# A change to a kernel

A Trainium2 kernel in Tile for eight cores. Each change is traced through the code before it is run; then its result is given, and at the end why.

## The inputs

From the reference program:

~~~python
kernel_name = 'mk_macaron_d1_jaxref_r8_c379bd'
~~~

The reference program's inputs, by name, type and shape, before any split over the cores:

~~~text
L0_attn_x: bfloat16 [8, 256, 128]
L0_attn_qkv_w: bfloat16 [384, 128]
L0_attn_proj_w: bfloat16 [128, 128]
L0_attn_proj_b: bfloat16 [128]
L0_attn_slopes: bfloat16 [16]
L0_ffn_router_w: bfloat16 [128, 8]
L0_ffn_w1: bfloat16 [8, 128, 352]
L0_ffn_v1: bfloat16 [8, 128, 352]
L0_ffn_w2: bfloat16 [8, 352, 128]
L0_ffn_bias: bfloat16 [128]
~~~

## The kernel

This version passes the check below.

~~~python
import numpy as np
import ml_dtypes
import concourse.bass as bass
import concourse.tile as tile
from concourse import mybir
F32 = mybir.dt.float32
F16 = mybir.dt.float16
BF = mybir.dt.bfloat16
U32 = mybir.dt.uint32
ACT = mybir.ActivationFunctionType
ALU = mybir.AluOpType
AX = mybir.AxisListType
NCORE = 8
N = 256
C = 128
H = 16
HD = 8
E = 8
F = 352
NCH = E * F // 128
def input_shard_spec():
    return {"L0_attn_x": (("core_a", "core_b", "hbm"), None, None)}
def _const_bf16():
    ident = np.eye(128, dtype=np.float32)
    sel = np.zeros((4, 128, 128), np.float32)
    selr = np.zeros((4, 128, 128), np.float32)
    for g in range(4):
        for j in range(4):
            for d in range(HD):
                h = 4 * g + j
                sel[g, h * HD + d, 32 * j + d] = 1.0
                if d < 4:
                    selr[g, h * HD + d + 4, 32 * j + d] = -1.0
                else:
                    selr[g, h * HD + d - 4, 32 * j + d] = 1.0
    j_ = np.arange(128)[:, None]
    n_ = np.arange(128)[None, :]
    d_qk = np.minimum(n_ - j_, 0).astype(np.float32)
    d_kq = np.minimum(j_ - n_, 0).astype(np.float32)
    aug_s = np.zeros((128, 2, N), np.float32)
    aug_c = np.zeros((128, 2, N), np.float32)
    pos = np.arange(N)
    late = (pos >= 128).astype(np.float32)
    early = 1.0 - late
    for j in range(4):
        aug_s[32 * j + 8, 0] = late
        aug_c[32 * j + 8, 1] = pos * early
        aug_c[32 * j + 9, 0] = -pos * late
        aug_s[32 * j + 9, 1] = early
        aug_c[32 * j + 10, 1] = -1.0
    esel = np.zeros((128, 128), np.float32)
    for p in range(128):
        esel[p // 16, p] = 1.0
    parts = [ident] + list(sel) + list(selr) + [d_qk, d_kq, aug_s.reshape(128, 512), aug_c.reshape(128, 512), esel]
    return np.concatenate(parts, axis=1).astype(ml_dtypes.bfloat16)
def _const_trig():
    inv = 1.0 / 10000.0 ** (np.arange(0, HD, 2, dtype=np.float32) / HD)
    fr = np.arange(N, dtype=np.float32)[:, None] * inv[None, :]
    cos = np.cos(fr).T
    sin = np.sin(fr).T
    rows = np.arange(128) % 4
    sc = HD ** -0.5
    t = np.stack([cos[rows] * sc, cos[rows], sin[rows] * sc, sin[rows]], axis=1)
    return np.ascontiguousarray(t.reshape(128, 4 * N)).astype(np.float32)
def kernel(tc, ins, outs):
    nc = tc.nc
    out = outs[0]
    x_in = ins["L0_attn_x"]
    cb_np = _const_bf16()
    cb_d = nc.inline_tensor(cb_np, name="cb_tab")
    trig_d = nc.inline_tensor(_const_trig(), name="trig_tab")
    with tc.sbuf_pool(name="w", bufs=1) as wp, tc.sbuf_pool(name="s", bufs=2) as sp, \
         tc.psum_pool(name="pu", bufs=2) as pu, tc.psum_pool(name="pv", bufs=2) as pv, \
         tc.psum_pool(name="py", bufs=1) as py:
        xb = wp.tile([128, 2, C], BF, name="xb")
        nc.sync.dma_start(out=xb[:], in_=x_in[0].rearrange("(i p) d -> p i d", p=128))
        cb = wp.tile([128, cb_np.shape[1]], BF, name="cb")
        nc.scalar.dma_start(out=cb[:], in_=cb_d[:, :])
        w1 = wp.tile([128, E * F], BF, name="w1")
        v1 = wp.tile([128, E * F], BF, name="v1")
        w2 = wp.tile([128, NCH, C], BF, name="w2")
        rw = wp.tile([128, E], BF, name="rw")
        nc.gpsimd.dma_start(out=rw[:], in_=ins["L0_ffn_router_w"][:, :])
        nc.sync.dma_start(out=w1[:].rearrange("d (e f) -> d e f", e=E), in_=ins["L0_ffn_w1"].rearrange("e d f -> d e f"))
        nc.sync.dma_start(out=v1[:].rearrange("d (e f) -> d e f", e=E), in_=ins["L0_ffn_v1"].rearrange("e d f -> d e f"))
        nc.sync.dma_start(out=w2[:], in_=ins["L0_ffn_w2"].rearrange("e f d -> (e f) d").rearrange("(p c) d -> p c d", c=NCH))
        qw = wp.tile([128, 3, C], BF, name="qw")
        nc.scalar.dma_start(out=qw[:], in_=ins["L0_attn_qkv_w"].rearrange("(t p) c -> p t c", p=128))
        pw = wp.tile([128, C], BF, name="pw")
        nc.scalar.dma_start(out=pw[:], in_=ins["L0_attn_proj_w"][:, :])
        rows = wp.tile([1, 2, C], BF, name="rows")
        nc.gpsimd.dma_start(out=rows[:, 0, :], in_=ins["L0_ffn_bias"][None, :])
        nc.gpsimd.dma_start(out=rows[:, 1, :], in_=ins["L0_attn_proj_b"][None, :])
        slp = wp.tile([128, H], BF, name="slp")
        nc.gpsimd.dma_start(out=slp[:], in_=ins["L0_attn_slopes"][None, :].broadcast_to([128, H]))
        slg = wp.tile([128, 4], BF, name="slg")
        for j in range(4):
            nc.gpsimd.dma_start(
                out=slg[32 * j:32 * j + 32, :],
                in_=ins["L0_attn_slopes"].rearrange("(g j) -> j g", j=4)[j:j + 1, :].broadcast_to([32, 4]),
                allow_slow_non_contiguous=True)
        trig = wp.tile([128, 4 * N], F32, name="trig")
        nc.sync.dma_start(out=trig[:], in_=trig_d[:, :])
        o = 0
        ident = cb[:, 0:128]
        sel = [cb[:, 128 + 128 * g:256 + 128 * g] for g in range(4)]
        selr = [cb[:, 640 + 128 * g:768 + 128 * g] for g in range(4)]
        d_qk = cb[:, 1152:1280]
        d_kq = cb[:, 1280:1408]
        aug_s = cb[:, 1408:1920]
        aug_c = cb[:, 1920:2432]
        esel_b = cb[0:8, 2432:2560]
        id16 = wp.tile([128, 128], F16, name="id16")
        nc.vector.tensor_copy(out=id16[:], in_=ident)
        esel = wp.tile([8, 128], F16, name="esel")
        nc.vector.tensor_copy(out=esel[:], in_=esel_b)
        mhalf = wp.tile([128, 2], F32, name="mhalf")
        nc.gpsimd.memset(mhalf[:], -0.5)
        econst = wp.tile([128, 2 * E], F32, name="econst")
        nc.gpsimd.memset(econst[:], float(np.e))
        ones = wp.tile([1, 128], BF, name="ones")
        nc.gpsimd.memset(ones[:], 1.0)
        iot = wp.tile([128, 2, E], F32, name="iot")
        nc.gpsimd.iota(iot[:], pattern=[[0, 2], [1, E]], base=0, channel_multiplier=0, allow_small_or_imprecise_dtypes=True)
        hb = wp.tile([1, C], BF, name="hb")
        nc.scalar.mul(out=hb[:], in_=rows[:, 0, :], mul=0.5)
        xf = wp.tile([128, 2, C], F32, name="xf")
        nc.vector.tensor_copy(out=xf[:], in_=xb[:])
        sl8 = wp.tile([128, H], F32, name="sl8")
        nc.gpsimd.tensor_scalar(out=sl8[:], in0=slp[:], scalar1=8.0, scalar2=None, op0=ALU.mult)
        sg8 = wp.tile([128, 4], F32, name="sg8")
        nc.gpsimd.tensor_scalar(out=sg8[:], in0=slg[:], scalar1=8.0, scalar2=None, op0=ALU.mult)
        sI = wp.tile([128, H, 128], BF, name="sI")
        augs = [wp.tile([128, 512], BF, name=f"aug{g}") for g in range(4)]
        def attn_consts():
            for h in range(H):
                nc.gpsimd.tensor_scalar(out=sI[:, h, :], in0=ident, scalar1=sl8[:, h:h + 1], scalar2=None, op0=ALU.mult)
            for g in range(4):
                nc.vector.scalar_tensor_tensor(out=augs[g][:], in0=aug_s, scalar=sg8[:, g:g + 1], in1=aug_c, op0=ALU.mult, op1=ALU.add)
        wT = wp.tile([128, 4, 128], BF, name="wT")
        def weight_transposes():
            ps = pv.tile([128, 4, 128], BF, tag="v", name="wt_ps")
            for t in range(3):
                nc.tensor.transpose(out=ps[:, t, :], in_=qw[:, t, :], identity=ident)
            nc.tensor.transpose(out=ps[:, 3, :], in_=pw[:], identity=ident)
            nc.vector.tensor_copy(out=wT[:], in_=ps[:])
        def layernorm_T(xt, dst):
            st = sp.tile([128, 2, 6], F32, tag="st", name="st")
            mv = sp.tile([128, 2, 2], F32, tag="mv", name="mv")
            rstd = sp.tile([128, 2], F32, tag="rstd", name="rstd")
            xn = sp.tile([128, 2, C], F16, tag="xn", name="xn")
            for i in range(2):
                nc.vector.bn_stats(out=st[:, i, :], in_=xt[:, i, :])
                nc.vector.bn_aggr(out=mv[:, i, :], in_=st[:, i, :])
            ve = sp.tile([128, 2], F32, tag="ve", name="ve")
            nc.vector.tensor_scalar(out=ve[:], in0=mv[:, :, 1], scalar1=1e-5, scalar2=None, op0=ALU.add)
            nc.gpsimd.tensor_tensor(out=rstd[:], in0=ve[:], in1=mhalf[:], op=ALU.pow)
            ps = pv.tile([128, 2, 128], F16, tag="v", name="lnT")
            for i in range(2):
                nc.vector.tensor_scalar(out=xn[:, i, :], in0=xt[:, i, :], scalar1=mv[:, i, 0:1], scalar2=rstd[:, i:i + 1],
                                        op0=ALU.subtract, op1=ALU.mult)
                nc.tensor.transpose(out=ps[:, i, :], in_=xn[:, i, :], identity=id16[:])
            nc.vector.tensor_copy(out=dst[:].rearrange("p (i t) -> p i t", i=2), in_=ps[:])
        def router(xnT, G):
            lg_ps = pv.tile([128, 2, E], F32, tag="v", name="lg_ps")
            for i in range(2):
                nc.tensor.matmul(out=lg_ps[:, i, :], lhsT=xnT[:, i * 128:(i + 1) * 128], rhs=rw[:], start=(i == 0), stop=(i == 1),
                                 skip_group_check=True)
            lg = sp.tile([128, 2, E], F32, tag="lg", name="lg")
            nc.vector.tensor_copy(out=lg[:], in_=lg_ps[:])
            mx = sp.tile([128, 2, 8], F32, tag="mx", name="mx")
            ix = sp.tile([128, 2, 8], U32, tag="ix", name="ix")
            for i in range(2):
                nc.vector.max(out=mx[:, i, :], in_=lg[:, i, :])
                nc.vector.max_index(out=ix[:, i, :], in_max=mx[:, i, :], in_values=lg[:, i, :])
            z = sp.tile([128, 2, E], F32, tag="z", name="z")
            nc.vector.tensor_tensor(out=z[:], in0=lg[:], in1=mx[:, :, 0:1].broadcast_to([128, 2, E]), op=ALU.subtract)
            ez = sp.tile([128, 2, E], F32, tag="ez", name="ez")
            nc.gpsimd.tensor_tensor(out=ez[:].rearrange("p a b -> p (a b)"), in0=econst[:], in1=z[:].rearrange("p a b -> p (a b)"), op=ALU.pow)
            sm = sp.tile([128, 2], F32, tag="sm", name="sm")
            nc.vector.tensor_reduce(out=sm[:], in_=ez[:], axis=AX.X, op=ALU.add)
            rs = sp.tile([128, 2], F32, tag="rs", name="rs")
            nc.vector.reciprocal(out=rs[:], in_=sm[:])
            ixf = sp.tile([128, 2, 2], F32, tag="ixf", name="ixf")
            nc.vector.tensor_copy(out=ixf[:], in_=ix[:, :, 0:2])
            mk = sp.tile([128, 2, E], F32, tag="mk", name="mk")
            mk2 = sp.tile([128, 2, E], F32, tag="mk2", name="mk2")
            nc.vector.tensor_tensor(out=mk[:], in0=iot[:], in1=ixf[:, :, 0:1].broadcast_to([128, 2, E]), op=ALU.is_equal)
            nc.vector.tensor_tensor(out=mk2[:], in0=iot[:], in1=ixf[:, :, 1:2].broadcast_to([128, 2, E]), op=ALU.is_equal)
            nc.vector.tensor_tensor(out=mk[:], in0=mk[:], in1=mk2[:], op=ALU.add)
            ga = sp.tile([128, 2, E], F32, tag="ga", name="ga")
            nc.vector.tensor_tensor(out=ga[:], in0=ez[:], in1=rs[:].rearrange("p (a o) -> p a o", o=1).broadcast_to([128, 2, E]), op=ALU.mult)
            gt = sp.tile([128, 2, E], F16, tag="gt", name="gt")
            nc.vector.scalar_tensor_tensor(out=gt[:], in0=ga[:], scalar=0.5, in1=mk[:], op0=ALU.mult, op1=ALU.mult)
            gT_ps = pv.tile([8, 2, 128], F16, tag="v", name="gT_ps")
            for i in range(2):
                nc.tensor.transpose(out=gT_ps[:, i, :], in_=gt[:, i, :], identity=id16[:])
            gT = sp.tile([8, 2, 128], F16, tag="gT", name="gT")
            nc.vector.tensor_copy(out=gT[:], in_=gT_ps[:])
            G_ps = pv.tile([128, N], F32, tag="v", name="G_ps")
            nc.tensor.matmul(out=G_ps[:], lhsT=esel[:], rhs=gT[:].rearrange("e i t -> e (i t)"), start=True, stop=True)
            nc.vector.tensor_copy(out=G[:], in_=G_ps[:])
        def ffn(xt, dst):
            xnT = sp.tile([128, N], F16, tag="xnT", name="xnT")
            layernorm_T(xt, xnT)
            G = sp.tile([128, N], BF, tag="G", name="G")
            y = [py.tile([128, 512], F32, tag=f"y{i}", name=f"y{i}") for i in range(2)]
            for i in range(2):
                nc.tensor.matmul(out=y[i][:, 0:C], lhsT=ones[:], rhs=hb[:], start=True, stop=False)
            router(xnT, G)
            blocks = [(b, min(4, NCH - b)) for b in range(0, NCH, 4)]
            hs = []
            for c0, n in blocks:
                u = pu.tile([128, 4, N], F32, tag="u", name="u")
                for k in range(n):
                    nc.tensor.matmul(out=u[:, k, :], lhsT=w1[:, c0 + k::NCH], rhs=xnT[:], start=(k % 2 == 0), stop=True, skip_group_check=True)
                g = sp.tile([128, 4, N], BF, tag="g", name="g", bufs=3)
                nc.scalar.activation(out=g[:, 0:n, :], in_=u[:, 0:n, :], func=ACT.Gelu)
                t = sp.tile([128, 4, N], BF, tag="t", name="t", bufs=3)
                h = sp.tile([128, 4, N], BF, tag="h", name="h", bufs=3)
                for k0 in range(0, n, 2):
                    v = pv.tile([128, 2, N], F32, tag="v", name="v")
                    for k in range(2):
                        nc.tensor.matmul(out=v[:, k, :], lhsT=v1[:, c0 + k0 + k::NCH], rhs=xnT[:], start=(k == 0), stop=True, skip_group_check=True)
                    nc.vector.tensor_tensor(out=t[:, k0:k0 + 2, :], in0=v[:], in1=g[:, k0:k0 + 2, :], op=ALU.mult)
                    eng = nc.gpsimd if k0 == 0 else nc.vector
                    eng.tensor_tensor(out=h[:, k0:k0 + 2, :], in0=t[:, k0:k0 + 2, :],
                                      in1=G[:].rearrange("p (o t) -> p o t", o=1).broadcast_to([128, 2, N]), op=ALU.mult)
                for k in range(n):
                    for i in range(2):
                        nc.tensor.matmul(out=y[i][:, 0:C], lhsT=h[:, k, i * 128:(i + 1) * 128], rhs=w2[:, c0 + k, :],
                                         start=False, stop=(c0 + k == NCH - 1))
            for i in range(2):
                nc.vector.tensor_tensor(out=dst[:, i, :], in0=y[i][:, 0:C], in1=xt[:, i, :], op=ALU.add)
        def attention(xt, dst):
            xnT = sp.tile([128, N], F16, tag="xnT", name="xnT")
            layernorm_T(xt, xnT)
            qk_ps = pv.tile([128, 2, N], F32, tag="v", name="qk_ps")
            for t in range(2):
                nc.tensor.matmul(out=qk_ps[:, t, :], lhsT=wT[:, t, :], rhs=xnT[:], start=(t == 0), stop=True, skip_group_check=True)
            A = sp.tile([128, 512], BF, tag="A", name="A")
            B = sp.tile([128, 512], BF, tag="B", name="B")
            qkf = qk_ps[:].rearrange("p a b -> p (a b)")
            nc.vector.tensor_tensor(out=A[:], in0=qkf, in1=trig[:, 0:512], op=ALU.mult)
            nc.vector.tensor_tensor(out=B[:], in0=qkf, in1=trig[:, 512:1024], op=ALU.mult)
            v_ps = pv.tile([128, 2, C], F32, tag="v", name="v_ps")
            for i in range(2):
                nc.tensor.matmul(out=v_ps[:, i, :], lhsT=xnT[:, i * 128:(i + 1) * 128], rhs=wT[:, 2, :], start=(i == 0), stop=True, skip_group_check=True)
            V = sp.tile([128, 2, H, HD + 1], BF, tag="V", name="V")
            nc.gpsimd.memset(V[:, :, :, HD:HD + 1], 1.0)
            nc.scalar.copy(out=V[:, :, :, 0:HD], in_=v_ps[:].rearrange("p i (h d) -> p i h d", d=HD))
            O_ps = py.tile([128, 2, H, HD + 1], F32, tag="y0", name="O_ps")
            first = [True]
            for g in range(4):
                qk_g_ps = pv.tile([128, 512], F32, tag="v", name="qk_g_ps")
                nc.tensor.matmul(out=qk_g_ps[:], lhsT=sel[g], rhs=A[:], start=True, stop=False)
                nc.tensor.matmul(out=qk_g_ps[:], lhsT=selr[g], rhs=B[:], start=False, stop=True)
                qk = sp.tile([128, 512], BF, tag="qk", name="qk")
                nc.vector.tensor_tensor(out=qk[:], in0=qk_g_ps[:], in1=augs[g][:], op=ALU.add)
                M = sp.tile([128, 2, 128], BF, tag="M", name="M")
                nc.gpsimd.memset(M[:], 0.0)
                Mv = M[:].rearrange("p i (j r) -> p j i r", r=32)
                S = [pu.tile([128, 2, 2, 256], F32, tag="u", name="S") for _ in range(2)]
                for i in range(2):
                    for j in range(4):
                        nc.tensor.matmul(out=S[j // 2][:, j % 2, i, :], lhsT=qk[32 * j:32 * j + 32, i * 128:(i + 1) * 128],
                                         rhs=qk[32 * j:32 * j + 32, 256:512], start=(i == 0), stop=False, skip_group_check=True)
                for j in range(4):
                    for i in range(2):
                        nc.tensor.matmul(out=S[j // 2][:, j % 2, i, i * 128:(i + 1) * 128], lhsT=sI[:, 4 * g + j, :], rhs=d_qk,
                                         start=False, stop=True, skip_group_check=True)
                for jj in range(2):
                    nc.vector.tensor_reduce(out=Mv[:, 2 * jj:2 * jj + 2, :, 10], in_=S[jj][:], axis=AX.X, op=ALU.max)
                Mt = pv.tile([128, 2, 128], BF, tag="v", name="Mt")
                for i in range(2):
                    nc.tensor.transpose(out=Mt[:, i, :], in_=M[:, i, :], identity=ident)
                q2 = sp.tile([128, N], BF, tag="q2", name="q2")
                nc.vector.tensor_tensor(out=q2[:], in0=Mt[:].rearrange("p i t -> p (i t)"), in1=qk[:, 0:256], op=ALU.add)
                T = [pu.tile([128, 2, 2, 256], F32, tag="u", name="T") for _ in range(2)]
                for i in range(2):
                    for j in range(4):
                        nc.tensor.matmul(out=T[j // 2][:, j % 2, i, :], lhsT=qk[32 * j:32 * j + 32, 256 + i * 128:256 + (i + 1) * 128],
                                         rhs=q2[32 * j:32 * j + 32, :], start=(i == 0), stop=False, skip_group_check=True)
                for j in range(4):
                    for i in range(2):
                        nc.tensor.matmul(out=T[j // 2][:, j % 2, i, i * 128:(i + 1) * 128], lhsT=sI[:, 4 * g + j, :], rhs=d_kq,
                                         start=False, stop=True, skip_group_check=True)
                P = sp.tile([128, 4, 2, 256], BF, tag="P", name="P")
                for jj in range(2):
                    nc.scalar.activation(out=P[:, 2 * jj:2 * jj + 2, :, :], in_=T[jj][:], func=ACT.Exp)
                for j in range(4):
                    h = 4 * g + j
                    for i in range(2):
                        for kt in range(2):
                            nc.tensor.matmul(out=O_ps[:, i, h, :], lhsT=P[:, j, kt, i * 128:(i + 1) * 128], rhs=V[:, kt, h, :],
                                             start=first[0], stop=(kt == 1), skip_group_check=True)
                            first[0] = False
            rec = sp.tile([128, 2, H, 1], F32, tag="rec", name="rec")
            nc.vector.reciprocal(out=rec[:], in_=O_ps[:, :, :, HD:HD + 1])
            On = sp.tile([128, 2, C], BF, tag="On", name="On")
            nc.vector.tensor_tensor(out=On[:].rearrange("p i (h d) -> p i h d", d=HD), in0=O_ps[:, :, :, 0:HD],
                                    in1=rec[:].broadcast_to([128, 2, H, HD]), op=ALU.mult)
            OT_ps = pv.tile([128, 2, 128], BF, tag="v", name="OT_ps")
            for i in range(2):
                nc.tensor.transpose(out=OT_ps[:, i, :], in_=On[:, i, :], identity=ident)
            OT = sp.tile([128, 2, 128], BF, tag="OT", name="OT")
            nc.vector.tensor_copy(out=OT[:], in_=OT_ps[:])
            pr = py.tile([128, 2, C], F32, tag="y1", name="pr")
            for i in range(2):
                nc.tensor.matmul(out=pr[:, i, :], lhsT=OT[:, i, :], rhs=wT[:, 3, :], start=(i == 0), stop=False, skip_group_check=True)
                nc.tensor.matmul(out=pr[:, i, :], lhsT=ones[:], rhs=rows[:, 1, :], start=False, stop=True, skip_group_check=True)
            nc.vector.tensor_tensor(out=dst[:], in0=pr[:], in1=xt[:], op=ALU.add)
        x1 = wp.tile([128, 2, C], F32, name="x1")
        x2 = wp.tile([128, 2, C], F32, name="x2")
        mine = wp.tile([128, 2, C], BF, name="mine")
        every = wp.tile([128, NCORE, 2, C], BF, name="every")
        ffn(xf, x1)
        attn_consts()
        weight_transposes()
        attention(x1, x2)
        ffn(x2, mine)
        with tc.collective(replica_groups=[list(range(NCORE))], shared_outs=[every[:]], sems=1) as cc:
            (recv,) = cc.sems
            cc.remote_dma_broadcast_einops(every[:].rearrange("p r i d -> p r (i d)"), mine[:].rearrange("p i d -> p (i d)"),
                                           remote_sem=recv, repeat="R p f -> S p R f")
            cc.wait_inc(recv, 16, acquire=[every[:]])
        nc.sync.dma_start(out=out.rearrange("r (i p) d -> p r i d", p=128), in_=every[:])
~~~

## The check

Each version is built for the chip and then run in the instruction-level simulator with its race detector on. The run must end, and the outputs must be finite and agree with the reference within bounds. A version can fail by a data race, a semaphore race, a deadlock, NaN or inf, wrong values, a read of memory that it has not written, or a refusal by the build. The simulator fills memory that was never written with NaN and refuses most reads of bytes that still belong to an earlier tile. Tile gives a tile its slot at its first write; tiles of one tag take their slots in the order in which the code first writes them, while other ready work may be reordered; a deadlock over slots is found when the kernel is built.

## Change 1, to the kernel above

~~~diff
--- before.py
+++ after.py
@@ -68,26 +68,31 @@
     x_in = ins["L0_attn_x"]
     cb_np = _const_bf16()
     cb_d = nc.inline_tensor(cb_np, name="cb_tab")
+    c16_np = np.zeros((128, 256), np.float16)
+    c16_np[:, 0:128] = np.eye(128)
+    for p in range(128):
+        c16_np[p // 16, 128 + p] = 1.0
+    c16_d = nc.inline_tensor(c16_np, name="c16_tab")
     trig_d = nc.inline_tensor(_const_trig(), name="trig_tab")
     with tc.sbuf_pool(name="w", bufs=1) as wp, tc.sbuf_pool(name="s", bufs=2) as sp, \
          tc.psum_pool(name="pu", bufs=2) as pu, tc.psum_pool(name="pv", bufs=2) as pv, \
          tc.psum_pool(name="py", bufs=1) as py:
         xb = wp.tile([128, 2, C], BF, name="xb")
         nc.sync.dma_start(out=xb[:], in_=x_in[0].rearrange("(i p) d -> p i d", p=128))
-        cb = wp.tile([128, cb_np.shape[1]], BF, name="cb")
-        nc.scalar.dma_start(out=cb[:], in_=cb_d[:, :])
+        c16 = wp.tile([128, 256], F16, name="c16")
+        nc.scalar.dma_start(out=c16[:], in_=c16_d[:, :])
         w1 = wp.tile([128, E * F], BF, name="w1")
         v1 = wp.tile([128, E * F], BF, name="v1")
         w2 = wp.tile([128, NCH, C], BF, name="w2")
         rw = wp.tile([128, E], BF, name="rw")
-        nc.gpsimd.dma_start(out=rw[:], in_=ins["L0_ffn_router_w"][:, :])
         nc.sync.dma_start(out=w1[:].rearrange("d (e f) -> d e f", e=E), in_=ins["L0_ffn_w1"].rearrange("e d f -> d e f"))
+        nc.scalar.dma_start(out=rw[:], in_=ins["L0_ffn_router_w"][:, :])
         nc.sync.dma_start(out=v1[:].rearrange("d (e f) -> d e f", e=E), in_=ins["L0_ffn_v1"].rearrange("e d f -> d e f"))
         nc.sync.dma_start(out=w2[:], in_=ins["L0_ffn_w2"].rearrange("e f d -> (e f) d").rearrange("(p c) d -> p c d", c=NCH))
         qw = wp.tile([128, 3, C], BF, name="qw")
-        nc.scalar.dma_start(out=qw[:], in_=ins["L0_attn_qkv_w"].rearrange("(t p) c -> p t c", p=128))
+        nc.sync.dma_start(out=qw[:], in_=ins["L0_attn_qkv_w"].rearrange("(t p) c -> p t c", p=128))
         pw = wp.tile([128, C], BF, name="pw")
-        nc.scalar.dma_start(out=pw[:], in_=ins["L0_attn_proj_w"][:, :])
+        nc.sync.dma_start(out=pw[:], in_=ins["L0_attn_proj_w"][:, :])
         rows = wp.tile([1, 2, C], BF, name="rows")
         nc.gpsimd.dma_start(out=rows[:, 0, :], in_=ins["L0_ffn_bias"][None, :])
         nc.gpsimd.dma_start(out=rows[:, 1, :], in_=ins["L0_attn_proj_b"][None, :])
@@ -99,9 +104,10 @@
                 out=slg[32 * j:32 * j + 32, :],
                 in_=ins["L0_attn_slopes"].rearrange("(g j) -> j g", j=4)[j:j + 1, :].broadcast_to([32, 4]),
                 allow_slow_non_contiguous=True)
+        cb = wp.tile([128, cb_np.shape[1]], BF, name="cb")
+        nc.sync.dma_start(out=cb[:], in_=cb_d[:, :])
         trig = wp.tile([128, 4 * N], F32, name="trig")
         nc.sync.dma_start(out=trig[:], in_=trig_d[:, :])
-        o = 0
         ident = cb[:, 0:128]
         sel = [cb[:, 128 + 128 * g:256 + 128 * g] for g in range(4)]
         selr = [cb[:, 640 + 128 * g:768 + 128 * g] for g in range(4)]
@@ -109,23 +115,23 @@
         d_kq = cb[:, 1280:1408]
         aug_s = cb[:, 1408:1920]
         aug_c = cb[:, 1920:2432]
-        esel_b = cb[0:8, 2432:2560]
-        id16 = wp.tile([128, 128], F16, name="id16")
-        nc.vector.tensor_copy(out=id16[:], in_=ident)
-        esel = wp.tile([8, 128], F16, name="esel")
-        nc.vector.tensor_copy(out=esel[:], in_=esel_b)
-        mhalf = wp.tile([128, 2], F32, name="mhalf")
-        nc.gpsimd.memset(mhalf[:], -0.5)
-        econst = wp.tile([128, 2 * E], F32, name="econst")
-        nc.gpsimd.memset(econst[:], float(np.e))
+        id16 = c16[:, 0:128]
+        esel = c16[0:8, 128:256]
+        nc.scalar.preload_act_table_set("natural_log_exp_and_others")
+        junk = wp.tile([128, 512], BF, name="junk")
+        nc.vector.memset(junk[:], 0.0)
         ones = wp.tile([1, 128], BF, name="ones")
-        nc.gpsimd.memset(ones[:], 1.0)
+        nc.vector.memset(ones[:], 1.0)
+        epsc = wp.tile([128, 1], F32, name="epsc")
+        nc.vector.memset(epsc[:], 1e-5)
         iot = wp.tile([128, 2, E], F32, name="iot")
         nc.gpsimd.iota(iot[:], pattern=[[0, 2], [1, E]], base=0, channel_multiplier=0, allow_small_or_imprecise_dtypes=True)
         hb = wp.tile([1, C], BF, name="hb")
-        nc.scalar.mul(out=hb[:], in_=rows[:, 0, :], mul=0.5)
-        xf = wp.tile([128, 2, C], F32, name="xf")
-        nc.vector.tensor_copy(out=xf[:], in_=xb[:])
+        nc.gpsimd.tensor_scalar(out=hb[:], in0=rows[:, 0, :], scalar1=0.5, scalar2=None, op0=ALU.mult)
+        def warm(k, n=512):
+            wt = pv.tile([128, 512], F32, tag="v", name="warm")
+            for _ in range(k):
+                nc.tensor.matmul(out=wt[:, 0:n], lhsT=junk[:, 0:128], rhs=junk[:, 0:n], start=True, stop=True)
         sl8 = wp.tile([128, H], F32, name="sl8")
         nc.gpsimd.tensor_scalar(out=sl8[:], in0=slp[:], scalar1=8.0, scalar2=None, op0=ALU.mult)
         sg8 = wp.tile([128, 4], F32, name="sg8")
@@ -152,16 +158,16 @@
             for i in range(2):
                 nc.vector.bn_stats(out=st[:, i, :], in_=xt[:, i, :])
                 nc.vector.bn_aggr(out=mv[:, i, :], in_=st[:, i, :])
-            ve = sp.tile([128, 2], F32, tag="ve", name="ve")
-            nc.vector.tensor_scalar(out=ve[:], in0=mv[:, :, 1], scalar1=1e-5, scalar2=None, op0=ALU.add)
-            nc.gpsimd.tensor_tensor(out=rstd[:], in0=ve[:], in1=mhalf[:], op=ALU.pow)
+            lnv = sp.tile([128, 2], F32, tag="lnv", name="lnv")
+            nc.scalar.activation(out=lnv[:], in_=mv[:, :, 1], func=ACT.Ln, bias=epsc[:])
+            nc.scalar.activation(out=rstd[:], in_=lnv[:], func=ACT.Exp, scale=-0.5)
             ps = pv.tile([128, 2, 128], F16, tag="v", name="lnT")
             for i in range(2):
                 nc.vector.tensor_scalar(out=xn[:, i, :], in0=xt[:, i, :], scalar1=mv[:, i, 0:1], scalar2=rstd[:, i:i + 1],
                                         op0=ALU.subtract, op1=ALU.mult)
-                nc.tensor.transpose(out=ps[:, i, :], in_=xn[:, i, :], identity=id16[:])
+                nc.tensor.transpose(out=ps[:, i, :], in_=xn[:, i, :], identity=id16)
             nc.vector.tensor_copy(out=dst[:].rearrange("p (i t) -> p i t", i=2), in_=ps[:])
-        def router(xnT, G):
+        def router(xnT):
             lg_ps = pv.tile([128, 2, E], F32, tag="v", name="lg_ps")
             for i in range(2):
                 nc.tensor.matmul(out=lg_ps[:, i, :], lhsT=xnT[:, i * 128:(i + 1) * 128], rhs=rw[:], start=(i == 0), stop=(i == 1),
@@ -175,8 +181,14 @@
                 nc.vector.max_index(out=ix[:, i, :], in_max=mx[:, i, :], in_values=lg[:, i, :])
             z = sp.tile([128, 2, E], F32, tag="z", name="z")
             nc.vector.tensor_tensor(out=z[:], in0=lg[:], in1=mx[:, :, 0:1].broadcast_to([128, 2, E]), op=ALU.subtract)
+            th = sp.tile([128, 2, E], F32, tag="th", name="th")
+            nc.scalar.activation(out=th[:], in_=z[:], func=ACT.Tanh, scale=0.5)
+            den = sp.tile([128, 2, E], F32, tag="den", name="den")
+            nc.vector.tensor_scalar(out=den[:], in0=th[:], scalar1=-1.0, scalar2=1.0, op0=ALU.mult, op1=ALU.add)
+            rden = sp.tile([128, 2, E], F32, tag="rden", name="rden")
+            nc.vector.reciprocal(out=rden[:], in_=den[:])
             ez = sp.tile([128, 2, E], F32, tag="ez", name="ez")
-            nc.gpsimd.tensor_tensor(out=ez[:].rearrange("p a b -> p (a b)"), in0=econst[:], in1=z[:].rearrange("p a b -> p (a b)"), op=ALU.pow)
+            nc.vector.scalar_tensor_tensor(out=ez[:], in0=th[:], scalar=1.0, in1=rden[:], op0=ALU.add, op1=ALU.mult)
             sm = sp.tile([128, 2], F32, tag="sm", name="sm")
             nc.vector.tensor_reduce(out=sm[:], in_=ez[:], axis=AX.X, op=ALU.add)
             rs = sp.tile([128, 2], F32, tag="rs", name="rs")
@@ -192,44 +204,85 @@
             nc.vector.tensor_tensor(out=ga[:], in0=ez[:], in1=rs[:].rearrange("p (a o) -> p a o", o=1).broadcast_to([128, 2, E]), op=ALU.mult)
             gt = sp.tile([128, 2, E], F16, tag="gt", name="gt")
             nc.vector.scalar_tensor_tensor(out=gt[:], in0=ga[:], scalar=0.5, in1=mk[:], op0=ALU.mult, op1=ALU.mult)
+            return gt
+        def gate_bcast(gt, G):
             gT_ps = pv.tile([8, 2, 128], F16, tag="v", name="gT_ps")
             for i in range(2):
-                nc.tensor.transpose(out=gT_ps[:, i, :], in_=gt[:, i, :], identity=id16[:])
+                nc.tensor.transpose(out=gT_ps[:, i, :], in_=gt[:, i, :], identity=id16)
             gT = sp.tile([8, 2, 128], F16, tag="gT", name="gT")
             nc.vector.tensor_copy(out=gT[:], in_=gT_ps[:])
             G_ps = pv.tile([128, N], F32, tag="v", name="G_ps")
-            nc.tensor.matmul(out=G_ps[:], lhsT=esel[:], rhs=gT[:].rearrange("e i t -> e (i t)"), start=True, stop=True)
+            nc.tensor.matmul(out=G_ps[:], lhsT=esel, rhs=gT[:].rearrange("e i t -> e (i t)"), start=True, stop=True)
             nc.vector.tensor_copy(out=G[:], in_=G_ps[:])
         def ffn(xt, dst):
             xnT = sp.tile([128, N], F16, tag="xnT", name="xnT")
             layernorm_T(xt, xnT)
+            nc.scalar.preload_act_table_set("gelu_and_others")
             G = sp.tile([128, N], BF, tag="G", name="G")
-            y = [py.tile([128, 512], F32, tag=f"y{i}", name=f"y{i}") for i in range(2)]
-            for i in range(2):
-                nc.tensor.matmul(out=y[i][:, 0:C], lhsT=ones[:], rhs=hb[:], start=True, stop=False)
-            router(xnT, G)
+            Gb = G[:].rearrange("p (o t) -> p o t", o=1).broadcast_to([128, 2, N])
+            gt = router(xnT)
             blocks = [(b, min(4, NCH - b)) for b in range(0, NCH, 4)]
-            hs = []
-            for c0, n in blocks:
+            nb = len(blocks)
+            y = [None, None]
+            gs = [None] * nb
+            hs = [None] * nb
+            def u_stage(s):
+                c0, n = blocks[s]
                 u = pu.tile([128, 4, N], F32, tag="u", name="u")
                 for k in range(n):
                     nc.tensor.matmul(out=u[:, k, :], lhsT=w1[:, c0 + k::NCH], rhs=xnT[:], start=(k % 2 == 0), stop=True, skip_group_check=True)
-                g = sp.tile([128, 4, N], BF, tag="g", name="g", bufs=3)
+                g = sp.tile([128, 4, N], BF, tag="g", name="g", bufs=4)
                 nc.scalar.activation(out=g[:, 0:n, :], in_=u[:, 0:n, :], func=ACT.Gelu)
-                t = sp.tile([128, 4, N], BF, tag="t", name="t", bufs=3)
-                h = sp.tile([128, 4, N], BF, tag="h", name="h", bufs=3)
+                gs[s] = g
+            def v_stage(s):
+                c0, n = blocks[s]
+                g = gs[s]
+                t = sp.tile([128, 4, N], BF, tag="t", name="t", bufs=4)
+                h = sp.tile([128, 4, N], BF, tag="h", name="h", bufs=4)
+                hs[s] = h
                 for k0 in range(0, n, 2):
                     v = pv.tile([128, 2, N], F32, tag="v", name="v")
                     for k in range(2):
                         nc.tensor.matmul(out=v[:, k, :], lhsT=v1[:, c0 + k0 + k::NCH], rhs=xnT[:], start=(k == 0), stop=True, skip_group_check=True)
-                    nc.vector.tensor_tensor(out=t[:, k0:k0 + 2, :], in0=v[:], in1=g[:, k0:k0 + 2, :], op=ALU.mult)
-                    eng = nc.gpsimd if k0 == 0 else nc.vector
-                    eng.tensor_tensor(out=h[:, k0:k0 + 2, :], in0=t[:, k0:k0 + 2, :],
-                                      in1=G[:].rearrange("p (o t) -> p o t", o=1).broadcast_to([128, 2, N]), op=ALU.mult)
+                    if k0 == 2 and s in (1, 2, 3):
+                        vb = sp.tile([128, 2, N], BF, tag="vb", name="vb", bufs=3)
+                        nc.scalar.copy(out=vb[:], in_=v[:])
+                        nc.vector.tensor_tensor(out=t[:, k0:k0 + 2, :], in0=vb[:], in1=g[:, k0:k0 + 2, :], op=ALU.mult)
+                    else:
+                        nc.vector.tensor_tensor(out=t[:, k0:k0 + 2, :], in0=v[:], in1=g[:, k0:k0 + 2, :], op=ALU.mult)
+                    eng = nc.gpsimd if k0 == 0 and s < nb - 1 else nc.vector
+                    eng.tensor_tensor(out=h[:, k0:k0 + 2, :], in0=t[:, k0:k0 + 2, :], in1=Gb, op=ALU.mult)
+            def y_stage(s):
+                c0, n = blocks[s]
+                if s == 0:
+                    for i in range(2):
+                        y[i] = py.tile([128, 512], F32, tag=f"y{i}", name=f"y{i}")
                 for k in range(n):
                     for i in range(2):
-                        nc.tensor.matmul(out=y[i][:, 0:C], lhsT=h[:, k, i * 128:(i + 1) * 128], rhs=w2[:, c0 + k, :],
-                                         start=False, stop=(c0 + k == NCH - 1))
+                        nc.tensor.matmul(out=y[i][:, 0:C], lhsT=hs[s][:, k, i * 128:(i + 1) * 128], rhs=w2[:, c0 + k, :],
+                                         start=(s == 0 and k == 0), stop=(c0 + k == NCH - 1))
+                if s == 0:
+                    for i in range(2):
+                        nc.tensor.matmul(out=y[i][:, 0:C], lhsT=ones[:], rhs=hb[:], start=False, stop=False)
+            u_stage(0)
+            u_stage(1)
+            v_stage(0)
+            u_stage(2)
+            v_stage(1)
+            gate_bcast(gt, G)
+            u_stage(3)
+            y_stage(0)
+            v_stage(2)
+            u_stage(4)
+            y_stage(1)
+            v_stage(3)
+            u_stage(5)
+            y_stage(2)
+            v_stage(4)
+            y_stage(3)
+            v_stage(5)
+            y_stage(4)
+            y_stage(5)
             for i in range(2):
                 nc.vector.tensor_tensor(out=dst[:, i, :], in0=y[i][:, 0:C], in1=xt[:, i, :], op=ALU.add)
         def attention(xt, dst):
@@ -314,11 +367,13 @@
         x2 = wp.tile([128, 2, C], F32, name="x2")
         mine = wp.tile([128, 2, C], BF, name="mine")
         every = wp.tile([128, NCORE, 2, C], BF, name="every")
-        ffn(xf, x1)
-        attn_consts()
-        weight_transposes()
-        attention(x1, x2)
-        ffn(x2, mine)
+        with tc.manual_schedule(engines={mybir.EngineType.PE, mybir.EngineType.Activation}):
+            warm(8)
+            ffn(xb, x1)
+            weight_transposes()
+            attn_consts()
+            attention(x1, x2)
+            ffn(x2, mine)
         with tc.collective(replica_groups=[list(range(NCORE))], shared_outs=[every[:]], sems=1) as cc:
             (recv,) = cc.sems
             cc.remote_dma_broadcast_einops(every[:].rearrange("p r i d -> p r (i d)"), mine[:].rearrange("p i d -> p (i d)"),
~~~

### Trace

1. Hunks, in order.
 - Constants: `c16` [128,256] F16 replaces `id16` and `esel`; `cb` is loaded later; `rw`, `qw` and `pw` change queue.
 - `mhalf`, `econst` and `xf` go. `junk`, `epsc` and `warm` (tag `v`) come; `hb` moves to GpSimd; table preloads appear.
 - `layernorm_T`: Ln then Exp replace the pow, with new tag `lnv`.
 - `router`: Tanh, `den`, `rden` and `ez` replace the pow; the function now returns `gt`.
 - `gate_bcast` is split out and writes `G` (tags `gT`, `v`, `G`).
 - `ffn`: `u_stage`, `v_stage` and `y_stage` are called in a skewed order; `g`, `t` and `h` have 4 bufs, `vb` has 3; the bias matmul follows y's first block.
 - The body is wrapped in `manual_schedule` for PE and Activation, and `xb` goes into the first `ffn`.

2. Constants. Who writes the bytes under the names `id16` and `esel`? `nc.scalar.dma_start(out=c16[:], in_=c16_d[:, :])` fills all 256 columns. Columns 0..127 are the identity. Row p // 16 of columns 128..255 gets 1.0 at column 128+p, so rows 0..7 hold 16 ones each, and `c16[0:8, 128:256]` is [8,128], as the old `esel` was. Both names are already access patterns, and their uses dropped `[:]` accordingly. `cb` is written by its DMA before `ident` is read in `weight_transposes` and `attn_consts`. `rw` is written before the router's matmul. These reads are covered.

3. Layernorm. `epsc` is memset to 1e-5, so Ln gives ln(var + 1e-5), and Exp with scale -0.5 gives its inverse root. `mhalf` and `ve` have no remaining reader. `xt` may now be the bf16 `xb`, which `bn_stats`, `tensor_scalar` and the final add take as a stream; the Trainium skill's VectorE page says compute is FP32 internally. The pointer scalars `mv` and `rstd` are both F32, so they share a dtype.

4. Router arithmetic. Is (1+tanh(z/2))/(1-tanh(z/2)) equal to e^z? Yes. Since z is at most 0, th lies in [-1, 0] and den in [1, 2], so no division by zero arises. For the maximum, z = 0 gives ez = 1; for very negative z the result is 0. The sum is at least 1, so `rs` is finite. `econst` has no remaining reader.

5. PSUM space. `u`, `S` and `T` tiles are 4 x 256 x 4 = 4096 bytes, two banks; two bufs make four. `v` tiles are at most 2048 bytes; two bufs make two. `y0` and `y1` take one each. The total is 8 banks, and `warm`, 512 fp32, fits one bank under tag `v`. All 8 warm matmuls use `start=True` and read `junk`, which was memset.

6. y accumulation. Could the bias be lost? For y[i], `start=(s == 0 and k == 0)` is true once, at s = 0, k = 0. The bias matmul, `start=False`, comes after k = 3 of stage 0 and adds to columns 0..127. y[0] and y[1] are separate banks, so neither start clears the other's bits. The final `stop` comes at chunk 21. The sum is complete.

7. Slots of the skewed loop. `blocks` starts at 0, 4, 8, 12, 16, 20 with n = 4,4,4,4,4,2, so nb = 6. `g` for stage 4 needs the slot of stage 0, whose readers in `v_stage(0)` precede it in the code; stage 5 needs stage 1's, likewise. `h` for stage 4 needs `hs[0]`, read by `y_stage(0)` earlier in the code. `vb` is written at s = 1, 2, 3, one per stage, in three slots. The two `u` slots are freed by each stage's Gelu. No slot cycle shows here.

8. The gate. Who writes `G` before its first read? `ffn` creates it with `G = sp.tile([128, N], BF, tag="G", name="G")`, which writes nothing, and `Gb` is a broadcast view of it. The only writer is the last line of `gate_bcast`: `nc.vector.tensor_copy(out=G[:], in_=G_ps[:])`. In the old code that copy sat at the end of `router(xnT, G)`, before any block. Now the calls run:
   - `u_stage(0)`, `u_stage(1)`
   - `v_stage(0)`
   - `u_stage(2)`, `v_stage(1)`
   - `gate_bcast(gt, G)`

   `v_stage(0)` issues `eng.tensor_tensor(out=h[:, k0:k0 + 2, :], in0=t[:, k0:k0 + 2, :], in1=Gb, op=ALU.mult)` twice, for k0 = 0 on GpSimd and k0 = 2 on VectorE. `v_stage(1)` does the same. Four multiplies therefore read `G` ahead of its sole write in the code.

9. Can that order be mended by scheduling? Dependencies are recorded as each instruction is traced. At the trace of these four multiplies no write of `G` exists, so no read-after-write edge on the copy can be formed. When the copy is traced, the earlier readers make it a write-after-read: it must come after them. Thus reordering cannot bring the copy in front. Listing only PE and Activation in `manual_schedule` changes nothing, since the multiplies and the copy are on GpSimd and VectorE, and the edge goes the wrong way. No memset or other write to `G` appears anywhere.

10. What the first read meets. In the first `ffn`, tag `G` has two bufs and this is its first tile; the tile gets a slot only at its first write, yet `Gb` is read earlier. Its 512 bytes per partition are unwritten for this tile, and have no slot of its own at that point. If bytes were read anyway, they would be NaN fill and would pass into `h`, then `y`. The read itself comes before that spread. Stages 2 to 5 call `v_stage` after `gate_bcast`, so their reads are in order; stages 0 and 1 are the fault, in both `ffn` calls.

11. Remaining places. `attn_consts` after `weight_transposes` still precedes `attention`, so `sI` and `augs` are written first. `hb` is made from `rows[:, 0, :]`, filled by its DMA, and GpSimd touches only SBUF there. The collective and the output DMA are untouched.

12. Weighing. Constants, arithmetic, banks, accumulation and slots close. The read of `G` by `v_stage(0)` and `v_stage(1)` ahead of its only writer holds on every schedule and on the first `ffn`. A build refusal on the same read, or NaN from it, is another possible face, but the fault itself is a read of unwritten memory. The forecast is that the version fails on that read.

Verdict before the run: it reads memory that it has not written, or goes out of bounds (chance of passing: 3 in 100).

### Result

The version read memory that it had not written, or went out of bounds.

~~~text
concourse.bass_interp.WorkerFailure: Worker process crashed during simulation: 1 (exit code 1), 2 (exit code 1), 3 (exit code 1), 4 (exit code 1), 5 (exit code 1), 6 (exit code 1), 7 (exit code 1), 8 (exit code 1)
Worker 1 raised RuntimeError: Attempt to read data for sbuf tensor G_194 (id: 42) accessed memory that's uninitialized
(The other workers' errors are in this exception's `raised`, and on stderr.)
~~~

## Trying a fix

Step 8 found this fault: the message's sbuf tensor `G_194` (id: 42) is a tile named `G`, reported by worker 1 and read before `gate_bcast` writes it. The call must precede `v_stage(0)`; moving it cures both early stages in both `ffn` calls.

~~~diff
--- before.py
+++ after.py
@@ -267,8 +267,8 @@
             u_stage(0)
             u_stage(1)
+            gate_bcast(gt, G)
             v_stage(0)
             u_stage(2)
             v_stage(1)
-            gate_bcast(gt, G)
             u_stage(3)
             y_stage(0)
~~~

The copy into `G` now comes before all multiplies by `Gb`, so each gets a read-after-write edge. The fixed PE order puts the gate's transposes after `u_stage(1)`; they need only the router, whose Tanh precedes the first Gelu. Tag `v` keeps its tiles and two slots, each freed by earlier work, so no cycle is expected. A second fault in the new activations or table preloads may have been hidden, but none shows. Chance of passing: 88 in 100.

The patched version passed the check.

The run confirms that calling `gate_bcast(gt, G)` before `v_stage(0)` suffices for the check; the patched version was not run on a chip. The fault is cured, with more order than needed: under the manual PE order, the matmuls of `v_stage(0)`, `u_stage(2)` and `v_stage(1)`, which do not read `G`, now follow the gate's matmul, so part of the skew that could overlap the router is given up. Deferring only the multiplies by `Gb` would keep it.

## Why change 1 failed

The rule is that a tile's reader must be traced after its writer: Tile forms the read-after-write edge from the code's order, and a view such as `Gb` is no write. It comes from the code and Tile's tracing of dependencies. Before the change, `router(xnT, G)` wrote `G` ahead of the block loop.

A chip would meet the fault too (not run): by the code, chunks 0 to 7 would be gated by stale bytes.

The trace in hindsight. The forecast was right. Step 8 decided it by listing the calls ahead of `gate_bcast`, and step 9 ruled out a reordering that could mend it. The counts that hold include 4+2+2 = 8 PSUM banks and nb = 6. Step 12 left open a build refusal or a NaN instead; the result settles that the read itself was stopped in the simulator. The pass of the patched version bears out that the other parts of the change hold in the check.

To carry over. When a change splits a function and skews the stages of a pipeline, list for each tile the first call that reads it, including through a view made early such as `Gb`, and check that its writer is called before that one in the code.
